# A change to a kernel

A Trainium2 kernel in Tile for eight cores. Each change is traced through the code before it is run; then its result is given, and at the end why.

## The inputs

From the reference program:

~~~python
kernel_name = 'mk_adaln_d1_jaxref_r4_c97d4c'
~~~

The reference program's inputs, by name, type and shape, before any split over the cores:

~~~text
L0_attn_x: bfloat16 [2, 2048, 256]
L0_attn_rms_mix_w: bfloat16 [256]
L0_attn_rms_ffn_w: bfloat16 [256]
L0_attn_Wg: bfloat16 [256, 256]
L0_attn_bg: bfloat16 [256]
L0_attn_Wv: bfloat16 [256, 256]
L0_attn_bv: bfloat16 [256]
L0_attn_Wd: bfloat16 [256, 256]
L0_attn_bd: bfloat16 [256]
L0_attn_W_gate: bfloat16 [768, 256]
L0_attn_W_up: bfloat16 [768, 256]
L0_attn_W_out: bfloat16 [256, 768]
L0_ffn_router_w: bfloat16 [256, 8]
L0_ffn_w1: bfloat16 [8, 256, 704]
L0_ffn_v1: bfloat16 [8, 256, 704]
L0_ffn_w2: bfloat16 [8, 704, 256]
L0_ffn_bias: bfloat16 [256]
L0_c: bfloat16 [2, 256]
L0_wmod: bfloat16 [256, 1536]
~~~

## The kernel

This version passes the check below.

~~~python
import numpy as np
from concourse import bass, mybir
from concourse.libnrt import ArmIdentity, get_dma_mask_from_physical
F32 = mybir.dt.float32
BF = mybir.dt.bfloat16
A = mybir.AluOpType
AF = mybir.ActivationFunctionType
ET = mybir.EngineType
X = mybir.AxisListType.X
G8 = [list(range(8))]
C = 160
R = C - 128
E0 = 3
def input_shard_spec():
    return {"L0_attn_x": ("core_a", ("core_b", "hbm"), None), "L0_c": ("core_a", None)}
def kernel(tc, ins, outs):
    nc = tc.nc
    pid = nc.gpsimd.partition_id()
    onehot = np.zeros((8, 8), np.float32)
    for r in range(8):
        if r % 4:
            onehot[r, r - 1] = 1.0
    onehot_d = nc.inline_tensor(onehot, name="carry_onehot")
    with tc.sbuf_pool(name="sb", bufs=1) as sb, tc.psum_pool(name="ps", bufs=1) as ps, \
            tc.tile_pool(name="dram", bufs=1, space=bass.MemoryType.DRAM) as dram, \
            tc.manual_schedule(engines={ET.PE, ET.Activation, ET.DVE, ET.SP}):
        body(tc, nc, ins, outs, pid, onehot_d, sb, ps, dram)
def body(tc, nc, ins, outs, pid, onehot_d, sb, ps, dram):
    V, S, P, T, Y = nc.vector, nc.scalar, nc.gpsimd, nc.tensor, nc.sync
    x_d = ins["L0_attn_x"]
    LNEXP = "natural_log_exp_and_others"
    def bank(tag, bufs, dt):
        return ps.tile([128, 512 if dt == F32 else 1024], dt, name=tag, tag=tag, bufs=bufs)
    def pH(dt=F32):
        return bank("pH", 4, dt)
    def pA(dt=F32):
        return bank("pA", 2, dt)
    def pY(dt=F32):
        return bank("pY", 2, dt)
    def fl(ap):
        return ap.rearrange("p a b -> p (a b)")
    cols = sb.tile([128, 1, 2], BF, name="cols")
    S.dma_start(out=cols[:, 0, :], in_=ins["L0_c"][0].rearrange("(k p) -> p k", p=128), allow_slow_non_contiguous=True)
    S.preload_act_table_set(LNEXP)
    x = sb.tile([128, 4, 256], BF, name="x")
    Y.dma_start(out=x[:], in_=x_d[0].rearrange("(j p) d -> p j d", p=128))
    wmod = sb.tile([128, 2, 1536], BF, name="wmod", tag="wm")
    wmd = ins["L0_wmod"].rearrange("(k p) n -> p k n", p=128)
    Y.dma_start(out=wmod[:, :, 0:512], in_=wmd[:, :, 0:512])
    wnat = {}
    for n in ("Wd", "Wg", "Wv"):
        wnat[n] = sb.tile([128, 2, 256], BF, name="n_" + n)
        Y.dma_start(out=wnat[n][:], in_=ins["L0_attn_" + n].rearrange("(c p) d -> p c d", p=128))
    names = [None, "L0_attn_rms_mix_w", "L0_attn_rms_ffn_w", "L0_attn_bg", "L0_attn_bv", "L0_attn_bd"]
    prow = sb.tile([10, 128], BF, name="prow")
    for i in range(1, 6):
        Y.dma_start(out=prow[i * 2 - 2:i * 2], in_=ins[names[i]].rearrange("(k p) -> k p", p=128))
    Y.dma_start(out=wmod[:, :, 512:1536], in_=wmd[:, :, 512:1536])
    identb = sb.tile([128, 128], BF, name="identb")
    identf = sb.tile([128, 128], F32, name="identf")
    onesb = sb.tile([128, 128], BF, name="onesb")
    trib = sb.tile([128, 128], BF, name="trib")
    iotar = sb.tile([128, C], BF, name="iotar")
    slot = sb.tile([128, 2], F32, name="slot")
    zer = sb.tile([128, 512], F32, name="zer")
    eps5 = sb.tile([128, 1], F32, name="eps5")
    eps6 = sb.tile([128, 1], F32, name="eps6")
    V.memset(eps5[:], 1e-5)
    V.memset(eps6[:], 1e-6)
    V.memset(onesb[:], 1.0)
    V.memset(identb[:], 1.0)
    V.memset(identf[:], 1.0)
    V.memset(trib[:], 1.0)
    V.memset(zer[:], 0.0)
    junk = sb.tile([128, 512], BF, name="junk")
    V.memset(junk[:], 0.0)
    P.affine_select(identf[:], identf[:], [[-1, 128]], A.is_equal, 0.0, base=0, channel_multiplier=1)
    P.affine_select(identb[:], identb[:], [[-1, 128]], A.is_equal, 0.0, base=0, channel_multiplier=1)
    ohm = sb.tile([128, 8], F32, name="ohm")
    P.dma_start(out=ohm[:], in_=onehot_d[bass.ds(pid, 1), :].to_broadcast([128, 8]))
    biasb = sb.tile([128, 256], BF, name="biasb")
    P.dma_start(out=biasb[:], in_=ins["L0_ffn_bias"][:].unsqueeze(0).to_broadcast([128, 256]))
    P.affine_select(trib[:], trib[:], [[1, 128]], A.is_gt, 0.0, base=0, channel_multiplier=-1)
    P.iota(iotar[:], [[1, C]], base=1, channel_multiplier=0, allow_small_or_imprecise_dtypes=True)
    P.iota(slot[:, 0:1], [[0, 1]], base=1, channel_multiplier=1, allow_small_or_imprecise_dtypes=True)
    for q in range(4):
        P.iota(slot[q * R:(q + 1) * R, 1:2], [[0, 1]], base=129, channel_multiplier=1, allow_small_or_imprecise_dtypes=True)
    for n in ("W_gate", "W_up"):
        wnat[n] = sb.tile([128, 6, 256], BF, name="n_" + n)
        Y.dma_start(out=wnat[n][:], in_=ins["L0_attn_" + n].rearrange("(c p) d -> p c d", p=128))
    wnat["W_out"] = sb.tile([128, 2, 768], BF, name="n_W_out")
    Y.dma_start(out=wnat["W_out"][:], in_=ins["L0_attn_W_out"].rearrange("(c p) d -> p c d", p=128))
    rwb = sb.tile([128, 2, 8], BF, name="rwb")
    Y.dma_start(out=rwb[:], in_=ins["L0_ffn_router_w"].rearrange("(k p) e -> p k e", p=128))
    w1 = sb.tile([128, 8, 2, 640], BF, name="w1")
    v1 = sb.tile([128, 8, 2, 640], BF, name="v1")
    wvt = sb.tile([128, 8, 2, 128], BF, name="wvt")
    w2 = sb.tile([128, 8, 5, 256], BF, name="w2")
    w2t = sb.tile([128, 8, 256], BF, name="w2t")
    def load_expert(e):
        for wt, n in ((w1, "w1"), (v1, "v1")):
            Y.dma_start(out=wt[:, e], in_=ins["L0_ffn_" + n][e, :, 0:640].rearrange("(k p) f -> p k f", p=128))
        if e % 4 == 0:
            for k in range(2):
                for o, n in ((0, "w1"), (64, "v1")):
                    Y.dma_start(out=wvt[:, e:e + 4, k, o:o + 64], in_=ins["L0_ffn_" + n][e:e + 4, k * 128:(k + 1) * 128, 640:704].rearrange("e p f -> p e f"))
            Y.dma_start(out=w2t[64:128, e:e + 4], in_=ins["L0_ffn_w2"][e:e + 4, 640:704].rearrange("e p d -> p e d"))
        Y.dma_start(out=w2[:, e], in_=ins["L0_ffn_w2"][e, 0:640].rearrange("(k p) d -> p k d", p=128))
    for e in range(E0):
        load_expert(e)
    def warm(n):
        pj = pH()
        for _ in range(n):
            T.matmul(pj[:], lhsT=onesb[:], rhs=junk[:], start=True, stop=True)
    sg0 = sb.tile([128, 2], F32, name="sg0")
    sc = sb.tile([128, 2], BF, name="sc")
    V.tensor_scalar(sg0[:], cols[:, 0, :], -1.0, 80.0, A.mult, A.min)
    S.activation(sg0[:], sg0[:], AF.Exp)
    st1 = sb.tile([128, 4, 6], F32, name="st1")
    mv1 = sb.tile([128, 4, 2], F32, name="mv1")
    rs1 = sb.tile([128, 4], F32, name="rs1")
    nm1 = sb.tile([128, 1], F32, name="nm1")
    z = sb.tile([128, 4, 256], F32, name="z", tag="s0")
    def stats(st, mv, j, src):
        V.bn_stats(st[:, j, :], src)
        V.bn_aggr(mv[:, j, :], st[:, j, :])
    def rstd(rs, mv, a, b):
        S.activation(rs[:, a:b], mv[:, a:b, 1], AF.Ln, bias=eps5[:])
        S.activation(rs[:, a:b], rs[:, a:b], AF.Exp, scale=-0.5)
    def zv(j):
        V.tensor_scalar(z[:, j, :], x[:, j, :], mv1[:, j, 0:1], rs1[:, j:j + 1], A.subtract, A.mult)
    for j in (0, 1):
        V.bn_stats(st1[:, j, :], x[:, j, :])
    for j in (0, 1):
        V.bn_aggr(mv1[:, j, :], st1[:, j, :])
    rstd(rs1, mv1, 0, 2)
    for j in (2, 3):
        V.bn_stats(st1[:, j, :], x[:, j, :])
    V.scalar_tensor_tensor(nm1[:], mv1[:, 0, 0:1], -1.0, rs1[:, 0:1], A.mult, A.mult)
    S.activation(z[:, 0, :], x[:, 0, :], AF.Identity, bias=nm1[:], scale=rs1[:, 0:1])
    for j in (2, 3):
        V.bn_aggr(mv1[:, j, :], st1[:, j, :])
    rstd(rs1, mv1, 2, 4)
    V.tensor_scalar(sg0[:], sg0[:], 1.0, None, A.add)
    V.reciprocal(sg0[:], sg0[:])
    zv(1)
    V.tensor_tensor(sc[:], sg0[:], cols[:, 0, :], A.mult)
    scb = sb.tile([128, 2, 128], BF, name="scb")
    P.tensor_copy(scb[:], sc[:].unsqueeze(2).to_broadcast([128, 2, 128]))
    pm = pY()
    def modcols(a, b):
        for j in range(a, b):
            for k in range(2):
                T.matmul(pm[:, j:j + 1], lhsT=wmod[:, k, j * 128:(j + 1) * 128], rhs=sc[:, k:k + 1], start=(k == 0), stop=(k == 1))
    warm(9)
    modcols(0, 4)
    warm(4)
    zv(2)
    zv(3)
    mod1 = sb.tile([128, 4], F32, name="mod1")
    ca1 = sb.tile([128, 2], F32, name="ca1")
    V.tensor_copy(mod1[:], pm[:, 0:4])
    V.tensor_scalar(ca1[:], mod1[:, 2:4], 1.0, None, A.add)
    sa = mod1[:, 0:2]
    h1T = sb.tile([128, 2, 512], F32, name="h1T", tag="s2")
    sq1 = sb.tile([128, 2, 512], BF, name="sq1", tag="sq")
    ptz = [pA(), pA()]
    for j in range(4):
        for k in range(2):
            T.transpose(ptz[k][:, j * 128:(j + 1) * 128], z[:, j, k * 128:(k + 1) * 128], identf[:])
    for k in range(2):
        S.activation(sq1[:, k, :], ptz[k][:], AF.Square, bias=sa[:, k:k + 1], scale=ca1[:, k:k + 1])
        q = 1 - k
        V.tensor_scalar(h1T[:, q, :], ptz[q][:], ca1[:, q:q + 1], sa[:, q:q + 1], A.mult, A.add)
    wT, ptw = {}, {}
    for n in ("Wd", "Wg", "Wv"):
        wT[n] = sb.tile([128, 2, 256], BF, name="t_" + n)
        ptw[n] = pH(BF)
        for k in range(2):
            for c in range(2):
                T.transpose(ptw[n][:, k * 256 + c * 128:k * 256 + (c + 1) * 128], wnat[n][:, c, k * 128:(k + 1) * 128], identb[:])
    pr1 = pH()
    def ssq(pr, sq):
        for k in range(2):
            T.matmul(pr[:], lhsT=onesb[:], rhs=sq[:, k, :], start=(k == 0), stop=(k == 1))
    rr = sb.tile([128, 512], F32, name="rr")
    def rms(pr):
        S.activation(rr[:], pr[:], AF.Ln, bias=eps6[:], scale=1.0 / 256)
        S.activation(rr[:], rr[:], AF.Exp, scale=-0.5)
    warm(2)
    T.matmul(pr1[:], lhsT=onesb[:], rhs=sq1[:, 0, :], start=True, stop=False)
    T.matmul(pr1[:], lhsT=onesb[:], rhs=sq1[:, 1, :], start=False, stop=True)
    rms(pr1)
    S.preload_act_table_set("sigmoid_and_others")
    colf = sb.tile([128, 6, 2], F32, name="colf")
    ptc = pH(BF)
    T.transpose(ptc[:, 0:10], prow[:], identb[0:10, 0:10])
    for n in ("Wd", "Wg", "Wv"):
        V.tensor_copy(fl(wT[n][:]), ptw[n][:, 0:512])
    V.tensor_copy(fl(colf[:, 1:6, :]), ptc[:, 0:10])
    modcols(4, 12)
    pgb = pY()
    for o in (512, 1280):
        for k in range(2):
            T.matmul(pgb[:, (o > 512) * 256:(o > 512) * 256 + 256], lhsT=scb[:, k, :], rhs=wmod[:, k, o:o + 256], start=(k == 0), stop=(k == 1))
    xn = sb.tile([128, 2, 512], BF, name="xn")
    for k in range(2):
        V.scalar_tensor_tensor(xn[:, k, :], h1T[:, k, :], colf[:, 1, k:k + 1], rr[:], A.mult, A.mult)
    mod2 = sb.tile([128, 8], F32, name="mod2")
    gsrc = sb.tile([128, 512], F32, name="gsrc")
    gt1 = sb.tile([128, 512], F32, name="gt1")
    gab = sb.tile([128, 512], F32, name="gab")
    gcol = sb.tile([128, 3, 2], F32, name="gcol")
    cb1 = sb.tile([128, 2], F32, name="cb1")
    rwx = sb.tile([128, 2, 3, 8], F32, name="rwx")
    rwh = sb.tile([128, 2, 3, 2, 8], BF, name="rwh")
    V.tensor_copy(mod2[:], pm[:, 4:12])
    sbm, ga = mod2[:, 2:4], gcol[:, 2, :]
    def clampg(t, u, src, eng):
        eng.tensor_scalar(t, src, 0.0, -0.5, A.is_ge, A.add)
        eng.tensor_tensor(u, src, t, A.mult)
        eng.tensor_scalar(u, u, 0.125, 4.0, A.max, A.mult)
        eng.tensor_tensor(u, u, t, A.mult)
    def pcol(c):
        return c.unsqueeze(2).to_broadcast([128, 2, 8])
    V.tensor_scalar(cb1[:], mod2[:, 4:6], 1.0, None, A.add)
    clampg(gcol[:, 0, :], gcol[:, 2, :], mod2[:, 0:2], V)
    P.tensor_tensor(rwx[:, :, 1, :], rwb[:], pcol(sbm), A.mult)
    P.tensor_tensor(rwx[:, :, 0, :], rwb[:], pcol(cb1[:]), A.mult)
    P.tensor_tensor(rwx[:, :, 2, :], rwx[:, :, 0, :], pcol(ga), A.mult)
    P.tensor_copy(rwh[:, :, :, 0, :], rwx[:])
    P.tensor_tensor(rwh[:, :, :, 1, :], rwx[:], rwh[:, :, :, 0, :], A.subtract)
    warm(3)
    hloc = sb.tile([128, 2, 512], F32, name="hloc", tag="s0")
    Pc = sb.tile([128, 2, 512], F32, name="Pc", tag="s3")
    av = sb.tile([128, 2, 512], F32, name="av", tag="s1")
    xs = sb.tile([128, 2, 512], F32, name="xs", tag="selT")
    acts = {}
    send = sb.tile([128, 4], F32, name="send")
    for n, m in (("Wd", 0), ("Wd", 1), ("Wg", 0), ("Wv", 0), ("Wg", 1), ("Wv", 1)):
        pg = pH()
        for k in range(2):
            T.matmul(pg[:], lhsT=wT[n][:, k, m * 128:(m + 1) * 128], rhs=xn[:, k, :], start=(k == 0), stop=(k == 1))
        t = sb.tile([128, 512], F32, name="act" + n, tag="act" + n, bufs=2)
        S.activation(t[:], pg[:], AF.Tanh if n == "Wv" else AF.Sigmoid, bias=colf[:, {"Wd": 5, "Wg": 3, "Wv": 4}[n], m:m + 1])
        acts[n, m] = t
        if n == "Wv":
            P.tensor_tensor(xs[:, m, :], acts["Wg", m][:], acts["Wv", m][:], A.mult)
        if (n, m) == ("Wd", 1):
            P.tensor_scalar(av[:, 1, :], t[:], 0.998, 0.001, A.mult, A.add)
    S.preload_act_table_set(LNEXP)
    S.activation(gsrc[:], pgb[:], AF.Copy)
    V.tensor_scalar(av[:, 0, :], acts["Wd", 0][:], 0.998, 0.001, A.mult, A.add)
    for m in range(2):
        V.tensor_tensor_scan(Pc[:, m, :], av[:, m, :], zer[:], 1.0, A.mult, A.add)
    V.tensor_copy(send[:, 0:2], Pc[:, :, 511])
    for m in range(2):
        V.tensor_tensor_scan(hloc[:, m, :], av[:, m, :], xs[:, m, :], 0.0, A.mult, A.add)
    V.tensor_copy(send[:, 2:4], hloc[:, :, 511])
    rec = sb.tile([128, 8, 4], F32, name="rec")
    with tc.collective(replica_groups=G8, shared_outs=[rec[:]], sems=1) as cc:
        inc = cc.remote_dma_broadcast_einops(rec[:], send[:], remote_sem=cc.sems[0], repeat="R p f -> S p R f")
        cc.wait_inc(cc.sems[0], inc, acquire=[rec[:]])
    hh = sb.tile([128, 2, 512], F32, name="hh", tag="s1")
    V.tensor_tensor(hh[:], h1T[:], hloc[:], A.add)
    gaB, gbB = gab[:, 0:256], gab[:, 256:512]
    gbias = sb.tile([128, 256], F32, name="gbias")
    for n in ("W_gate", "W_up"):
        wT[n] = sb.tile([128, 2, 768], BF, name="t_" + n)
        for k in range(2):
            pt = pH(BF)
            for c in range(6):
                T.transpose(pt[:, c * 128:(c + 1) * 128], wnat[n][:, c, k * 128:(k + 1) * 128], identb[:])
            S.activation(wT[n][:, k, :], pt[:, 0:768], AF.Copy)
    woT = sb.tile([128, 6, 264], BF, name="woT")
    wo1 = sb.tile([128, 6, 256], BF, name="wo1", tag="yv")
    for h in range(2):
        pt = pH(BF)
        for f in range(3):
            for c in range(2):
                T.transpose(pt[:, f * 256 + c * 128:f * 256 + (c + 1) * 128], wnat["W_out"][:, c, (h * 3 + f) * 128:(h * 3 + f + 1) * 128], identb[:])
        S.activation(fl(wo1[:, h * 3:h * 3 + 3, :]), pt[:, 0:768], AF.Copy)
    xT = sb.tile([128, 2, 512], BF, name="xT")
    pxt = pH(BF)
    for k in range(2):
        for j in range(4):
            T.transpose(pxt[:, k * 512 + j * 128:k * 512 + (j + 1) * 128], x[:, j, k * 128:(k + 1) * 128], identb[:])
    S.activation(fl(xT[:]), pxt[:], AF.Copy)
    pcs = pH()
    for k in range(2):
        T.matmul(pcs[:, 0:32], lhsT=onesb[:], rhs=rwh[:, k, 0:2].rearrange("p t h e -> p (t h e)"), start=(k == 0), stop=(k == 1))
    pwr = pH()
    for f in range(6):
        for c in range(2):
            T.matmul(pwr[:, f * 16:(f + 1) * 16], lhsT=wnat["W_out"][:, c, f * 128:(f + 1) * 128], rhs=rwh[:, c, 2].rearrange("p h e -> p (h e)"), start=(c == 0), stop=(c == 1))
    csc = sb.tile([128, 2, 8], F32, name="csc")
    wr = sb.tile([128, 6, 8], F32, name="wr")
    hin = sb.tile([128, 2], F32, name="hin")
    ss = sb.tile([128, 2, 8], F32, name="ss")
    sj = sb.tile([128, 2, 8], F32, name="sj")
    x1T = sb.tile([128, 2, 512], F32, name="x1T", tag="s2")
    sq2 = sb.tile([128, 2, 512], BF, name="sq2", tag="sq")
    V.memset(rec[:, 4, 0:2], 0.0)
    for m in range(2):
        V.tensor_tensor_scan(ss[:, m, :], rec[:, :, m], rec[:, :, 2 + m], 0.0, A.mult, A.add)
    V.tensor_tensor(sj[:], ss[:], ohm[:].unsqueeze(1).to_broadcast([128, 2, 8]), A.mult)
    V.reduce_sum(hin[:], sj[:], X)
    V.tensor_copy(w1[:, E0, 0, 0:2], hin[:])
    for e in range(E0, 8):
        load_expert(e)
    for m in range(2):
        V.scalar_tensor_tensor(x1T[:, m, :], Pc[:, m, :], hin[:, m:m + 1], hh[:, m, :], A.mult, A.add)
        S.activation(sq2[:, m, :], x1T[:, m, :], AF.Square)
    clampg(gt1[:], gab[:], gsrc[:], V)
    P.tensor_tensor(woT[:, 0:3, 0:256], wo1[:, 0:3, :], gaB.unsqueeze(1).to_broadcast([128, 3, 256]), A.mult)
    P.tensor_tensor(woT[:, 3:6, 0:256], wo1[:, 3:6, :], gaB.unsqueeze(1).to_broadcast([128, 3, 256]), A.mult)
    P.tensor_tensor(gbias[:], gbB, biasb[:], A.mult)
    pr2 = pH()
    ssq(pr2, sq2)
    rms(pr2)
    S.preload_act_table_set("silu_and_others")
    px = [(pA, pY)[j // 2]() for j in range(4)]
    for j in range(4):
        T.matmul(px[j][:, 0:256], lhsT=identb[:], rhs=x[:, j, :], start=True, stop=False)
        for k in range(2):
            for h in range(2):
                T.matmul(px[j][:, 256:264], lhsT=xT[:, k, j * 128:(j + 1) * 128], rhs=rwh[:, k, 0, h], start=False, stop=False)
    warm(4)
    xn2 = sb.tile([128, 2, 512], BF, name="xn2")
    for k in range(2):
        V.scalar_tensor_tensor(xn2[:, k, :], x1T[:, k, :], colf[:, 2, k:k + 1], rr[:], A.mult, A.mult)
    y1 = sb.tile([128, 2, 2, 512], BF, name="y1", tag="s3")
    for k in range(2):
        S.activation(y1[:, 0, k, :], x1T[:, k, :], AF.Identity, scale=ga[:, k:k + 1])
    V.reduce_sum(csc[:], pcs[:, 0:32].rearrange("p (t h e) -> p t e h", t=2, h=2), X)
    V.reduce_sum(wr[:], pwr[:, 0:96].rearrange("p (f h e) -> p f e h", f=6, h=2), X)
    V.tensor_scalar(csc[:, 0, :], csc[:, 0, :], -1.0, None, A.mult)
    V.tensor_copy(woT[:, :, 256:264], wr[:])
    for k in range(2):
        V.scalar_tensor_tensor(y1[:, 1, k, :], x1T[:, k, :], ga[:, k:k + 1], y1[:, 0, k, :], A.mult, A.subtract)
    hid = sb.tile([128, 6, 512], BF, name="hid")
    for f in range(6):
        pgt, pup = pH(), pH()
        for pt, n in ((pgt, "W_gate"), (pup, "W_up")):
            for k in range(2):
                T.matmul(pt[:], lhsT=wT[n][:, k, f * 128:(f + 1) * 128], rhs=xn2[:, k, :], start=(k == 0), stop=(k == 1))
        sg = sb.tile([128, 512], F32, name="sg", tag="actWd", bufs=2)
        S.activation(sg[:], pgt[:], AF.Silu)
        V.tensor_tensor(hid[:, f, :], sg[:], pup[:], A.mult)
    S.preload_act_table_set(LNEXP)
    for j in range(4):
        tk = slice(j * 128, (j + 1) * 128)
        for k in range(2):
            T.matmul(px[j][:, k * 128:(k + 1) * 128], lhsT=y1[:, 0, k, tk], rhs=identb[:], start=False, stop=False)
            for h, w in ((0, 0), (0, 1), (1, 0)):
                T.matmul(px[j][:, 256:264], lhsT=y1[:, h, k, tk], rhs=rwh[:, k, 0, w], start=False, stop=False)
    for j in range(4):
        for f in range(6):
            T.matmul(px[j][:, 0:264], lhsT=hid[:, f, j * 128:(j + 1) * 128], rhs=woT[:, f, :], start=False, stop=(f == 5))
    warm(5)
    st2 = sb.tile([128, 4, 6], F32, name="st2")
    mv2 = sb.tile([128, 4, 2], F32, name="mv2")
    rs2 = sb.tile([128, 4], F32, name="rs2")
    nm2 = sb.tile([128, 4], F32, name="nm2")
    lg = sb.tile([128, 4, 8], F32, name="lg")
    m8 = sb.tile([128, 4, 8], F32, name="m8")
    z2b = sb.tile([128, 4, 256], BF, name="z2b")
    x2b = sb.tile([128, 4, 256], F32, name="x2b", tag="s0")
    def r_bn(j):
        V.bn_stats(st2[:, j, :], px[j][:, 0:256])
    def r_ag(j):
        V.bn_aggr(mv2[:, j, :], st2[:, j, :])
        rstd(rs2, mv2, j, j + 1)
    def r_u(j):
        V.scalar_tensor_tensor(lg[:, j, :], csc[:, 0, :], mv2[:, j, 0:1], px[j][:, 256:264], A.mult, A.add)
    def r_nm(j):
        V.scalar_tensor_tensor(nm2[:, j:j + 1], mv2[:, j, 0:1], -1.0, rs2[:, j:j + 1], A.mult, A.mult)
    def r_lg(j):
        V.scalar_tensor_tensor(lg[:, j, :], lg[:, j, :], rs2[:, j:j + 1], csc[:, 1, :], A.mult, A.add)
    def r_z(j):
        S.activation(z2b[:, j, :], px[j][:, 0:256], AF.Identity, bias=nm2[:, j:j + 1], scale=rs2[:, j:j + 1])
    r_bn(0)
    r_ag(0)
    r_bn(1)
    r_u(0)
    r_nm(0)
    r_ag(1)
    r_z(0)
    r_bn(2)
    r_lg(0)
    r_u(1)
    r_nm(1)
    r_ag(2)
    r_z(1)
    V.max(m8[:, 0, :], lg[:, 0, :])
    r_bn(3)
    r_lg(1)
    r_u(2)
    r_ag(3)
    r_nm(2)
    r_lg(2)
    r_u(3)
    V.max(m8[:, 1, :], lg[:, 1, :])
    V.max(m8[:, 2, :], lg[:, 2, :])
    r_lg(3)
    r_z(2)
    V.max(m8[:, 3, :], lg[:, 3, :])
    Mb = sb.tile([128, 4, 8], BF, name="Mb")
    pg_ = sb.tile([128, 2, 8, 4], F32, name="pg_")
    ex = sb.tile([128, 4, 8], F32, name="ex")
    Z = sb.tile([128, 4], F32, name="Z")
    V.tensor_tensor(Mb[:], lg[:], m8[:, :, 1:2].to_broadcast([128, 4, 8]), A.is_ge)
    V.scalar_tensor_tensor(nm2[:, 3:4], mv2[:, 3, 0:1], -1.0, rs2[:, 3:4], A.mult, A.mult)
    r_z(3)
    V.tensor_tensor(ex[:], lg[:], m8[:, :, 0:1].to_broadcast([128, 4, 8]), A.subtract)
    pp = pH()
    T.matmul(pp[:, 0:32], lhsT=trib[:], rhs=fl(Mb[:]), start=True, stop=False)
    for i in range(3):
        for j in range(i + 1, 4):
            T.matmul(pp[:, j * 8:(j + 1) * 8], lhsT=onesb[:], rhs=Mb[:, i, :], start=False, stop=(i == 2))
    warm(1)
    S.activation(ex[:], ex[:], AF.Exp)
    S.preload_act_table_set("gelu_and_others")
    posv = pg_[:, 0].rearrange("p e j -> p j e")
    gatev = pg_[:, 1].rearrange("p e j -> p j e")
    V.scalar_tensor_tensor(posv, pp[:, 0:32].rearrange("p (j e) -> p j e", j=4), 1.0, Mb[:], A.add, A.mult)
    sel = sb.tile([128, 8, 4, C], BF, name="sel", tag="wm")
    def mksel(e):
        for j in range(4):
            V.tensor_scalar(sel[:, e, j, :], iotar[:], pg_[:, 0, e, j:j + 1], None, A.is_equal)
    def gather(e):
        pg = pA() if e else pH()
        for k in range(2):
            for j in range(4):
                T.matmul(pg[:, k * C:(k + 1) * C], lhsT=z2b[:, j, k * 128:(k + 1) * 128], rhs=sel[:, e, j, :], start=(j == 0), stop=(j == 3))
        hs = sb.tile([128, 2, C], BF, name="hs", tag="hs", bufs=2)
        for k in range(2):
            S.activation(hs[:, k, :], pg[:, k * C:(k + 1) * C], AF.Identity, bias=sbm[:, k:k + 1], scale=cb1[:, k:k + 1])
        return hs
    mksel(0)
    hs = gather(0)
    for j in range(4):
        S.activation(x2b[:, j, :], px[j][:, 0:256], AF.Copy)
    V.reduce_sum(Z[:], ex[:], X)
    V.reciprocal(Z[:], Z[:])
    V.tensor_tensor(ex[:], ex[:], Mb[:], A.mult)
    V.tensor_tensor(gatev, ex[:], Z[:].unsqueeze(2).to_broadcast([128, 4, 8]), A.mult)
    mksel(1)
    ptp = pH()
    T.transpose(ptp[0:64, 0:128], pg_[:].rearrange("p t e j -> p (t e j)"), identf[:])
    pgT = sb.tile([64, 128], BF, name="pgT")
    V.tensor_copy(pgT[:], ptp[0:64, 0:128])
    scr = dram.tile([2, 8, 512], BF, name="scr")
    Y.dma_start(out=scr[:].rearrange("t e (j p) -> (t e j) p", j=4), in_=pgT[:])
    def bcast(s):
        t = sb.tile([128, 2, 512], BF, name="pgB", tag="pgB", bufs=3)
        if s < 8:
            Y.dma_start(out=t[:], in_=scr[:, s, :].unsqueeze(0).to_broadcast([128, 2, 512]))
        else:
            for q in range(4):
                Y.dma_start(out=t[q * R:(q + 1) * R], in_=scr[:, (s - 8) * 4 + q, :].unsqueeze(0).to_broadcast([R, 2, 512]))
        return t
    order = [0, 1, 2, 3, 8, 4, 5, 6, 7, 9]
    pgB = {s: bcast(s) for s in order}
    for j in range(4):
        P.tensor_tensor(x2b[:, j, :], x2b[:, j, :], gbias[:], A.add)
    selT = sb.tile([128, 10, 512], BF, name="selT", tag="selT")
    yv = sb.tile([128, 10, 256], BF, name="yv", tag="yv")
    acc = [pA(), pY()]
    accj = [acc[j // 2][:, (j % 2) * 256:(j % 2) * 256 + 256] for j in range(4)]
    he = {}
    def up(e, half):
        pw, pv = pH(), pH()
        for i in range(3):
            f = half * 3 + i
            for pt, wt in ((pw, w1), (pv, v1)) if f < 5 else ((pw, wvt),):
                for k in range(2):
                    lhsT = wt[:, e, k, f * 128:f * 128 + 128] if f < 5 else wvt[:, e, k, :]
                    T.matmul(pt[:, i * C:(i + 1) * C], lhsT=lhsT, rhs=hs[:, k, :], start=(k == 0), stop=(k == 1))
        gl = sb.tile([128, 3 * C], BF, name="gl", tag="gl", bufs=3)
        n = (3 - half) * C
        S.activation(gl[:, 0:n], pw[:, 0:n], AF.Gelu)
        if half:
            S.activation(gl[64:128, n:n + C], pw[0:64, n:n + C], AF.Gelu)
        return pw, pv, gl
    def mul(e, half, pw, pv, gl):
        n = (3 - half) * C
        V.tensor_tensor(fl(he[e][:, half * 3:half * 3 + 3 - half, :]), gl[:, 0:n], pv[:, 0:n], A.mult)
        if half:
            V.tensor_tensor(he[e][64:128, 5, :], gl[64:128, n:n + C], pw[64:128, n:n + C], A.mult)
    def down(e):
        pt = pY()
        for f in range(6):
            if f < 5:
                T.matmul(pt[:, 0:256], lhsT=he[e][:, f, 0:128], rhs=w2[:, e, f, :], start=(f == 0), stop=False)
            else:
                T.matmul(pt[:, 0:256], lhsT=he[e][64:128, 5, 0:128], rhs=w2t[64:128, e, :], start=False, stop=True)
        return pt
    def downr(g, pt):
        for f in range(6):
            for q in range(4):
                e = g * 4 + q
                o = pt[q * R:(q + 1) * R, 0:256]
                if f < 5:
                    T.matmul(o, lhsT=he[e][:, f, 128:C], rhs=w2[:, e, f, :], start=(f == 0), stop=False, tile_position=(0, q * 32))
                else:
                    T.matmul(o, lhsT=he[e][64:128, 5, 128:C], rhs=w2t[64:128, e, :], start=False, stop=True, tile_position=(64, q * 32))
        return pt
    def ev(s, pt):
        V.tensor_tensor(yv[:, s, :], pt[:, 0:256], gbB, A.mult)
    def mkT(s):
        P.tensor_scalar(selT[:, s, :], pgB[s][:, 0, :], slot[:, s // 8:s // 8 + 1], None, A.is_equal)
        P.tensor_tensor(selT[:, s, :], selT[:, s, :], pgB[s][:, 1, :], A.mult)
    def comb(s, j):
        T.matmul(accj[j], lhsT=selT[:, s, j * 128:(j + 1) * 128], rhs=yv[:, s, :], start=(s == 0 and j % 2 == 0), stop=(s == 9 and j % 2 == 1))
    for s in order:
        mkT(s)
    for e in range(8):
        he[e] = sb.tile([128, 6, C], BF, name="he", tag="he", bufs=6)
        u0 = up(e, 0)
        hs_n = gather(e + 1) if e < 7 else None
        mul(e, 0, *u0)
        if e:
            pd = down(e - 1)
        if e < 6:
            mksel(e + 2)
        if e:
            ev(e - 1, pd)
        if e == 5:
            pd8 = downr(0, pA())
        if e > 1:
            for j in range(4):
                comb(e - 2, j)
        u1 = up(e, 1)
        mul(e, 1, *u1)
        if e == 5:
            ev(8, pd8)
        hs = hs_n
    for j in range(4):
        comb(6, j)
        comb(8, j)
    pd = down(7)
    ev(7, pd)
    pd = downr(1, pA())
    ev(9, pd)
    for j in range(4):
        comb(7, j)
    dst = sb.tile([128, 8, 4, 256], BF, name="dst", tag="w1")
    mine = sb.tile([128, 4, 256], BF, name="mine")
    o = outs[0].rearrange("b (q j p) d -> p (b q) j d", j=4, p=128)
    for j in range(4):
        comb(9, j)
    for j in range(4):
        V.tensor_tensor(mine[:, j, :], accj[j], x2b[:, j, :], A.add)
    with tc.collective(replica_groups=G8, shared_outs=[dst[:]], sems=4) as cc:
        for arm in tc.SwitchCoreId([ET.Pool], n=256):
            base = int(arm) - int(arm) % 8
            chip = [ArmIdentity(base + i, n=256) for i in range(8)]
            peers = {a.logical % 8: a.pa for a in chip}
            r, t = arm.logical % 8, peers[0]
            if r:
                for j in range(4):
                    cc.remote_dma(dst[:, r, j], mine[:, j], remote_sem=cc.sems[j], pid=t.pnc, routing_id=t.rid,
                                  dma_engine_mask=get_dma_mask_from_physical(arm.pa.phys, t.phys))
            else:
                cc.wait_entry_barrier(synchronizes=[dst[:]])
                tot = sum(bin(get_dma_mask_from_physical(peers[q].phys, t.phys)).count("1") for q in range(1, 8))
                for j in range(4):
                    cc.wait_inc(cc.sems[j], tot, acquire=[dst[:, 1:8, j]])
    ypid = Y.partition_id()
    Y.dma_start(out=o[:, 0], in_=mine[:], cond=(ypid == 0))
    for j in range(4):
        Y.dma_start(out=o[:, 1:8, j], in_=dst[:, 1:8, j], cond=(ypid == 0))
~~~

## The check

Each version is built for the chip and then run in the instruction-level simulator with its race detector on. The run must end, and the outputs must be finite and agree with the reference within bounds. A version can fail by a data race, a semaphore race, a deadlock, NaN or inf, wrong values, a read of memory that it has not written, or a refusal by the build. The simulator fills memory that was never written with NaN and refuses most reads of bytes that still belong to an earlier tile. Tile gives a tile its slot at its first write; tiles of one tag take their slots in the order in which the code first writes them, while other ready work may be reordered; a deadlock over slots is found when the kernel is built. The race detector takes semaphore waits and drains, with what follows from them, as order. Queue order serves between TensorE's matmuls and transposes, except in the row-tile case below; on another engine it does not order a compute instruction's write after an earlier compute instruction's read, whatever the distance. It also counts as data races, when nothing orders them, two engines on one PSUM bank and 32-partition quadrant, reads included; two matmuls from different row tiles of one tiling mode into one bank and quadrant; and two Pool instructions in which different Q7 cores both read or both write the same 16 partitions, the cores being counted from each operand's start partition. A wait on an engine's compute instruction covers its earlier compute instructions. Most reads of SBUF or PSUM bytes last written under another tensor's name are refused, padding included.

## Change 1, to the kernel above

~~~diff
--- before.py
+++ after.py
@@ -2,6 +2,7 @@
 from concourse import bass, mybir
 from concourse.libnrt import ArmIdentity, get_dma_mask_from_physical
 F32 = mybir.dt.float32
+I32 = mybir.dt.int32
 BF = mybir.dt.bfloat16
 A = mybir.AluOpType
 AF = mybir.ActivationFunctionType
@@ -418,6 +419,9 @@
     for i in range(3):
         for j in range(i + 1, 4):
             T.matmul(pp[:, j * 8:(j + 1) * 8], lhsT=onesb[:], rhs=Mb[:, i, :], start=False, stop=(i == 2))
+    pcn = pH()
+    for j in range(4):
+        T.matmul(pcn[:, 0:8], lhsT=onesb[:], rhs=Mb[:, j, :], start=(j == 0), stop=(j == 3))
     warm(1)
     S.activation(ex[:], ex[:], AF.Exp)
     S.preload_act_table_set("gelu_and_others")
@@ -445,6 +449,11 @@
     V.reciprocal(Z[:], Z[:])
     V.tensor_tensor(ex[:], ex[:], Mb[:], A.mult)
     V.tensor_tensor(gatev, ex[:], Z[:].unsqueeze(2).to_broadcast([128, 4, 8]), A.mult)
+    cmax = sb.tile([128, 1], F32, name="cmax")
+    cnt = sb.tile([128, 9], I32, name="cnt")
+    V.tensor_copy(cnt[:, 1:9], pcn[:, 0:8])
+    V.reduce_max(cmax[:], pcn[:, 0:8], X)
+    V.tensor_copy(cnt[:, 0:1], cmax[:])
     mksel(1)
     ptp = pH()
     T.transpose(ptp[0:64, 0:128], pg_[:].rearrange("p t e j -> p (t e j)"), identf[:])
@@ -515,7 +524,49 @@
         T.matmul(accj[j], lhsT=selT[:, s, j * 128:(j + 1) * 128], rhs=yv[:, s, :], start=(s == 0 and j % 2 == 0), stop=(s == 9 and j % 2 == 1))
     for s in order:
         mkT(s)
+    def overflow():
+        over = sb.tile([128, 8, 4], F32, name="over")
+        V.tensor_scalar(over[:], pg_[:, 0], float(C), None, A.is_gt)
+        V.tensor_tensor(over[:], over[:], pg_[:, 1], A.mult)
+        h2f = sb.tile([128, 2, 512], BF, name="h2f", tag="sq")
+        for k in range(2):
+            pt = pH(BF)
+            for j in range(4):
+                T.transpose(pt[:, j * 128:(j + 1) * 128], z2b[:, j, k * 128:(k + 1) * 128], identb[:])
+            S.activation(h2f[:, k, :], pt[:, 0:512], AF.Identity, bias=sbm[:, k:k + 1], scale=cb1[:, k:k + 1])
+        for e in range(8):
+            n_e = nc.values_load(cnt[0:1, 1 + e:2 + e], engines=[ET.PE, ET.Activation, ET.DVE], min_val=0, max_val=512)
+            with tc.If(n_e > C):
+                hef = []
+                for f in range(6):
+                    pw, pv = pH(), pH()
+                    for pt, wt in ((pw, w1), (pv, v1)) if f < 5 else ((pw, None),):
+                        for k in range(2):
+                            lhsT = wt[:, e, k, f * 128:f * 128 + 128] if f < 5 else wvt[:, e, k, :]
+                            T.matmul(pt[:], lhsT=lhsT, rhs=h2f[:, k, :], start=(k == 0), stop=(k == 1))
+                    gf = sb.tile([128, 512], BF, name="gf", tag="rr")
+                    if f % 2 == 0:
+                        hef.append(sb.tile([128, 2, 512], BF, name="hef", tag=("actWd", "actWg", "actWv")[f // 2], bufs=2))
+                    o = hef[f // 2][:, f % 2, :]
+                    if f < 5:
+                        S.activation(gf[:], pw[:], AF.Gelu)
+                        V.tensor_tensor(o, gf[:], pv[:], A.mult)
+                    else:
+                        S.activation(gf[64:128], pw[0:64], AF.Gelu)
+                        V.tensor_tensor(o[64:128], gf[64:128], pw[64:128], A.mult)
+                for j in range(4):
+                    pt = pA()
+                    for f in range(6):
+                        a = 0 if f < 5 else 64
+                        T.matmul(pt[:, 0:256], lhsT=hef[f // 2][a:128, f % 2, j * 128:(j + 1) * 128], rhs=w2[:, e, f, :] if f < 5 else w2t[64:128, e, :], start=(f == 0), stop=(f == 5))
+                    yo = sb.tile([128, 256], F32, name="yo", tag="s1")
+                    V.scalar_tensor_tensor(yo[:], pt[:, 0:256], over[:, e, j:j + 1], gbB, A.mult, A.mult)
+                    V.tensor_tensor(x2b[:, j, :], x2b[:, j, :], yo[:], A.add)
     for e in range(8):
+        if e == 7:
+            n_max = nc.values_load(cnt[0:1, 0:1], engines=[ET.PE, ET.Activation, ET.DVE], min_val=0, max_val=512)
+            with tc.If(n_max > C):
+                overflow()
         he[e] = sb.tile([128, 6, C], BF, name="he", tag="he", bufs=6)
         u0 = up(e, 0)
         hs_n = gather(e + 1) if e < 7 else None
~~~

### Trace

1. The diff by hunk.
 - Hunk 1 defines `I32`.
 - Hunk 2 adds `pcn = pH()` and four matmuls into columns 0:8 of that bank.
 - Hunk 3 adds `cmax` [128,1] F32 and `cnt` [128,9] I32, with three VectorE instructions that read `pcn` or `cmax`.
 - Hunk 4 adds `overflow()`: new tile `over`; tiles `h2f` (tag "sq"), `gf` ("rr"), `hef` ("actWd", "actWg", "actWv", two slots each) and `yo` ("s1"); banks from `pH` and `pA`; updates of `x2b`. At e == 7 it loads registers on three engines and puts the block under `tc.If(n_max > C)`.

2. `pcn`. Do the counts come out right? `start=(j == 0)` clears the bits, and j = 1, 2, 3 accumulate. `lhsT=onesb[:]` sums over all 128 partitions, so every row of `pcn[:, 0:8]` holds the number of tokens per expert, an exact integer up to 512. `Mb` is written in full by the earlier `is_ge`. Columns 0:8 are the only ones read. Correct.

3. Slots of `pH` (four) around `pcn`. First writes run in the order `pp`, `pcn`, `pj` of `warm(1)`, the `pg` of `gather(0)`, `ptp`. The fifth, `ptp`, needs a freed slot. `pp` is last read by the `posv` instruction, which stands on VectorE ahead of `mksel(0)` and needs nothing from `ptp`. `pcn` is released by `reduce_max`, ahead of `mksel(1)`. Can VectorE wait on TensorE there? Its inputs come from the four matmuls, issued before `gather(0)`. No cycle; the four slots are enough.

4. Hunk 3 operands. `V.tensor_copy(cnt[:, 1:9], pcn[:, 0:8])` reads PSUM fp32 and writes SBUF int32: one PSUM input, legal. `reduce_max` runs along the free dimension. `cnt[:, 0:1]` comes from `cmax`, just written on the same engine; the Trainium skill's VectorE page warns that a same-engine read-after-write is not safe without a semaphore, and Tile tracks that pair and emits the wait. All nine columns of `cnt` are written before `values_load` reads them on partition 0.

5. SBUF space, because the pool is nearly full. Large tiles: `w1`, `v1`, `w2` 61440; `wvt`, `w2t` 8192; "wm" 10240; the `n_` weights 12288; `x` 2048; constants and `biasb` 5184; "s0" to "s3" and "sq" 18432; "selT" 10240; "yv" 5120; the `t_` weights 9216; `woT` 3168; `xT`, `rr`, `xn`, `xn2` 8192; `gsrc`, `gt1`, `gab` 6144; the "act" tags 12288; `hid` 6144; `pgB` 6144; `gl` 2880; `he` 11520; `hs` 1280; `z2b`, `mine` 4096; `gbias`, `scb` 1536. That is 205792. Small tiles at 32-byte rounding add about 3072, so 208864. The SBUF page of the Trainium skill leaves about 208 KiB, 212992 bytes. The addition is `over` 128, `cnt` 64, `cmax` 32: 209088. It fits, with about 3.9 KB left.

6. Do the reused tags grow? `h2f` 2048 equals `sq2`'s 2048. `gf` is 1024 in a 2048 slot. `hef` is 2*512*2 = 2048, equal to an `act` slot. `yo` is 1024 in 4096. None grows. Earlier holders: `sq2` was last read by `ssq(pr2, sq2)`, `rr` by `xn2`, `hh` by `x1T`, the "actWd" slots by the `sg` products. All these reads precede the branch, so no slot waits for something after it.

7. `overflow()` PSUM, e = 0. Each f takes `pw, pv`; four `pH` slots turn over, as the Gelu reads `pw` and, for f < 5, VectorE's product reads `pv`. At f = 5 `pv` is requested and never written; a slot is given at first write, so none is held. For `pt = pA()`, one of two slots is held by `acc[0]` (first written by `comb(0, 0)` at e = 2) and the other was last used by `gather(7)` at e = 6, whose reader `S.activation(hs...)` precedes. The four j trips turn over that one slot after `scalar_tensor_tensor` reads it. No cycle appears.

8. Rows. At f = 5 only `o[64:128]` is written; the down product reads `hef[2][64:128, 1, ...]` with `w2t[64:128, e, :]`, the same 64 rows. `gf[64:128]` is written by the Gelu from `pw[0:64]` before its read. At f = 4 all 128 rows are written. In the middle trip f = 2 a new `hef` is taken from "actWg". No unwritten row is read.

9. Arithmetic if the branch is taken. `over = (pos > 160) * gate`; positions 1 to 160 are served by `iotar` and `slot` (1..128 and 129..160), so the sets are disjoint and complete. `h2f` applies `cb1` and `sbm` to transposed `z2b`, as `gather` does. `yo` is product * `over` * `gbB`, added to `x2b`, which the final `mine` sum reads. If not taken, `x2b` is unchanged and the old result stands. Values agree in both cases.

10. Lifetimes. `dst` shares tag "w1" with `w1`; the new reads of `w1` precede its first write in code, and its release covers all readers. `z2b`, `pg_`, `gab`, `mod2` have their own tags. `x2b` is written by Pool (`gbias` add) before VectorE's update; Tile orders that pair.

11. The branch itself. `values_load` names PE, Activation and DVE. Does the body use any other engine? It holds only `T`, `S` and `V` instructions: no Pool, no DMA. The three register copies come from the same cell, so the engines branch alike. Inner loads use `cnt[0:1, 1 + e:2 + e]`, up to column 8 of 9. The block is one scheduling unit; Pool's `mkT` and the `bcast` DMAs precede it and depend on nothing after it. How waits for skipped instructions are balanced is the builder's; the printed lines show no failing case.

12. Activation tables. `preload_act_table_set("gelu_and_others")` precedes, and the body uses Gelu and Identity only, both already used in the expert loop.

13. Weighing. No step found a fault. The riskiest new access is the conditional update of `x2b` with tiles reused from old tags; it closes on `engines=[ET.PE, ET.Activation, ET.DVE]` matching the body's engines and on the earlier readers all preceding the branch. The residual risk is in the build of the conditional under `manual_schedule`. The forecast is a pass.

Verdict before the run: it passes the check (chance of passing: 66 in 100).

### Result

The version deadlocked.

~~~text
concourse.bass_interp.DeadlockException: Deadlock detected!
Tile dst_2280 (needed by I-2290, InstRemoteDMABroadcastHostgenTriggerAnt from kernel.py::606) is waiting for a slot of tag 'w1' of pool 'sb' (bufs=1); all of that tag's slots are held by w1_165.
Tile pA_1391 (needed by I-1306, BassTileConditionalBlock from kernel.py::568) is waiting for a slot of tag 'pA' (without tag= or offset=, a tile's tag is its name) of pool 'ps' (bufs=2); only 1 of that tag's slots is held (by pA_825), but this control-flow block can't start until as many are free as its body uses.
If the tiles on a line above must be live at the same time, raise bufs= for their tag or give some of them another tag.
Core 0, ins I-2190, InstMatmult from kernel.py::488 deadlocked waiting for instruction I-1306, BassTileConditionalBlock from kernel.py::568 to start in instruction I-2190
Core 0, ins I-2190, InstMatmult from kernel.py::488 deadlocked waiting for instruction I-1494, InstMatmult from kernel.py::546 to start in instruction I-2190
Core 0, ins I-2190, InstMatmult from kernel.py::488 deadlocked waiting for instruction I-1926, InstMatmult from kernel.py::546 to start in instruction I-2190
Core 0, ins I-2190, InstMatmult from kernel.py::488 deadlocked waiting for instruction I-1318, InstMatmult from kernel.py::535 to start in instruction I-2190
Core 0, ins I-2190, InstMatmult from kernel.py::488 deadlocked waiting for instruction I-1818, InstMatmult from /op
~~~

## Trying a fix

The message says that block I-1306, `with tc.If(n_max > C)` at line 568, cannot start until tag `pA` has as many free slots as its body uses. `bufs=2`, and `pA_825` holds one. That holder is likely `acc[0]`, first written by `comb(0, 0)` at e == 2 and read only by the final `mine` sums, after the block. The body's `pt = pA()` makes four tiles per expert, so it claims both slots: a cycle. Matmul I-2190 in `up` and `dst_2280`, waiting for `w1_165`, are consequences; the message is cut after them. With a new `pt` on each trip, the body must take its down products from a tag wholly free at its start. `pY` is equally held, by `acc[1]`; `pH` keeps no tile across the branch, and the body already uses it.

~~~diff
--- before.py
+++ after.py
@@ -556,5 +556,5 @@
                         V.tensor_tensor(o[64:128], gf[64:128], pw[64:128], A.mult)
                 for j in range(4):
-                    pt = pA()
+                    pt = pH()
                     for f in range(6):
                         a = 0 if f < 5 else 64
~~~

The body then claims no `pA` or `pY` slot. All four `pH` banks have their last readers before e == 7: `mul(6, 1)` ends the last pair, and `gather(7)` used `pA`. The tags "sq", "rr", "s1" and the "act" ones are also drained, and no memory is added. The remaining risk is a second fault behind the deadlock: register loads, nested conditionals, or slots carried across the join. The arithmetic is unchanged. Chance of passing: 80 in 100.

The patched version passed the check.

The run confirms that taking `pt` from `pH` clears the block's wait; the patched version was not run on a chip. It cures the fault for the check and adds no ordering instruction. The down products give up the spare `pA` bank and share `pH` with the body's up products. No printed line shows whether any expert exceeded `C`, so the pass does not prove the branch's arithmetic. No other place needs mending.

## Why change 1 failed

What decides the case is that a Tile `If` is scheduled as one unit, and that per tag it needs its body's slots free before it starts; the second half comes from the message. Before the change no conditional stood here: `gather` and `downr` each took one `pA` tile in straight-line code, so the slot beside `acc[0]` could serve them in turn while the accumulator stayed live.

On a chip. The build stops while the instructions are being ordered, so no program exists and nothing reaches a chip.

The trace in hindsight. Step 7 went wrong. It saw that `acc[0]` holds a `pA` slot, then said "The four j trips turn over that one slot" and closed with "No cycle appears". That treats the slots of a conditional body as handed out tile by tile, as in straight-line code.

Step 11 wrote "The block is one scheduling unit" but did not carry it back to step 7, where it would have raised the question of what the block needs free at its entry.

Step 10 is right about the release of `w1`, but that release comes only if its readers can start. Step 13 placed the residual risk in the build of the conditional without naming a slot. The patched version passes with the space of step 5 and the arithmetic of step 9 unchanged.

To carry over. When a change puts tile allocations inside a Tile `If`, count per tag the slots its body uses against those free at the block's entry, leaving out any held by a tile that stays live past the block.
